# A change to a kernel

A Trainium2 kernel in raw Bass. Each change is traced through the code before it is run; then its result is given, and at the end why.

## The kernel

This version passes the check below. Parts that the changes do not touch are left out, as marked.

~~~python
import concourse.bass as bass
import numpy as np
from concourse import mybir
from collections import namedtuple
from contextlib import ExitStack
F32 = mybir.dt.float32
BF16 = mybir.dt.bfloat16
F16 = mybir.dt.float16
I32 = mybir.dt.int32
U32 = mybir.dt.uint32
U8 = mybir.dt.uint8
ALU = mybir.AluOpType
ACT = mybir.ActivationFunctionType
AX = mybir.AxisListType
B, CH, IMG = 8, 3, 64
S, D = 256, 192
T = B * S
P = 128
# ... lines 19 to 21 left out
EMB = 64
H = 12
# ... lines 24 to 26 left out
E, FF = 8, 768
# ... lines 28 to 32 left out
PADDED = 3
AHEAD = 8
class Chain:
    def __init__(self, eng, sem, turn=None, each=0):
        self.eng, self.sem, self.n, self.turn, self.each = eng, sem, 0, turn, each
    def link(self, ins):
        self.n += 1
        ins.then_inc(self.sem, 1)
        self.eng.wait_ge(self.sem, self.n if self.turn is None else self.turn * self.each + self.n)
    def end(self):
        assert self.n == self.each
class Core:
    def __init__(self, nc, ctx):
        self.nc, self.ctx, self.sems, self.kept, self.done = nc, ctx, [], [], []
        self.h = self.sb("h", [P, NT, D], F32)
        self.ident = self.sb("ident", [P, P], F32)
        self.ident16 = self.sb("ident16", [P, P], F16)
        self.identb = self.sb("identb", [P, P], BF16)
        self.stats = self.sb("stats", [P, NT, 6], F32)
        self.scale = self.sb("scale", [P, 6], F32)
# ... lines 53 to 55 left out
    def sb(self, name, shape, dt=F32, ctx=None, side="left"):
        return (ctx or self.ctx).enter_context(self.nc.sbuf_tensor(name, shape, dt, side=side))
    def ps(self, name, shape, dt=F32, ctx=None):
        return (ctx or self.ctx).enter_context(self.nc.psum_tensor(name, shape, dt))
    def sem(self, name):
        self.sems.append(self.nc.alloc_semaphore(name))
        return self.sems[-1]
    def lasting(self, name):
        self.kept.append(self.nc.alloc_semaphore(name))
# ... lines 65 to 72 left out
    def reuse_semaphores(self, last=False):
# ... lines 74 to 78 left out
MATRICES = ("m0_w1", "m0_w2", "m1_w1", "m1_w2", "sh_w1", "sh_w2")
class Weigher:
    def __init__(self, c, a, tag, first, last, ctx, buffers=3, stage=None, places=None, pieces=None, early=0, shared=0):
        self.c, self.a, self.first, self.last = c, a, first, last
# ... lines 83 to 93 left out
        rows, width = src.shape
        return self.places[self.place[n]][0:rows, 0:width], src, self.c.peaks[0:rows, m, e:e + 1]
    def load(self, sp, first=0, last=None):
# ... lines 97 to 105 left out
        src, _, out = self.piece(n)
# ... lines 107 to 109 left out
        src, _, out = self.piece(n)
        self.wait_staged(dve, n)
        self.c.nc.vector.tensor_reduce(out, src, AX.X, ALU.max, apply_absolute_value=True)\
# ... lines 113 to 115 left out
        rows, width = self.a[MATRICES[m]].shape[1:]
# ... lines 117 to 125 left out
        src, _, out = self.in_turn(i, q)
        dve.wait_ge(self.staged[q], i * 16 + 16)
        self.c.nc.vector.tensor_reduce(out, src, AX.X, ALU.max, apply_absolute_value=True)\
# ... lines 129 to 141 left out
        scale, unscale = self.c.scale[:, m], self.c.unscale[:, m]
# ... lines 143 to 147 left out
class Pieces:
    WIDTH = (2 * FF, FC * D)
    COUNT = 2 * E
    DIFFERED = 13
    THIRDS = 3
    PLACE = (0, 1, 2, 0, 1, 2, 0, 3, 4, 5, 1, 2, 0, 3, 4, 5)
# ... lines 154 to 156 left out
        self.room = c.sb("m0_pieces", [P, up + down + 8 * FF], F16, ctx, side="right")
# ... lines 158 to 164 left out
        self.high, self.low, self.framed, self.differed, self.lowered = (
            c.lasting(f"m0_{n}") for n in ("high", "low", "framed", "differed", "lowered"))
# ... lines 167 to 178 left out
        before = [m for m in range(n) if self.PLACE[m] == self.PLACE[n]]
# ... lines 180 to 190 left out
        src, hi, lo, scale = self.piece(n)
        act.wait_ge(self.staged[self.PLACE[n]], 16 * self.PLACE[0:n + 1].count(self.PLACE[n]))
        act.activation(hi, src, ACT.Identity, scale=scale).then_inc(self.high, 1)
    def difference(self, pe, n, banks):
        src, hi, lo, scale = self.piece(n)
# ... lines 196 to 206 left out
        src, hi, lo, scale = self.piece(n)
# ... lines 208 to 211 left out
        src, hi, lo, scale = self.piece(n)
# ... lines 213 to 219 left out
        self.room = c.sb("a0_room", [P, 4, 2 * FF], F32, ctx)
        self.wout = c.sb("a0_wout", [DC, 2, D], BF16, ctx)
        self.sc = c.sb("a0_sc", [P, len(self.NAMES)], F32, ctx)
        self.top = c.sb("a0_top", [P, 8], F32, ctx)
# ... lines 224 to 247 left out
def embed(c, a, scratch, out, proj, xnT, vf, views, scale_of, weigher):
    nc = c.nc
    XS = 4096.0
    EACH = 6
    xn, xs, qk, raw, pad, magic, early, rest = views
    st, sc, top, peak, col, wi = c.stats, proj.sc, proj.top, proj.peak, proj.col, proj.wi
# ... lines 254 to 260 left out
        r0 = rest[:, T + pixels:T + pixels + 2 * B * EMB].rearrange("p (a b f) -> p a b f", a=2, b=B)
        views_of, at = [], 0
        for parts, outer, inner in ((P, 8, B * 12), (P, 2, B * 48), (P, B, 8 * 12), (P, B, 2 * 48), (DC, 2, B * 64),
                                    (DC, B, P)):
# ... lines 265 to 293 left out
        turned, kept, summed, shifted, planted, mixed, zkept, hkept, fused, measured = (
            c.sem(n) for n in ("tok_turned", "tok_kept", "tok_summed", "tok_shifted", "tok_planted", "tok_mixed",
                               "tok_zkept", "tok_hkept", "tok_fused", "tok_measured"))
        folded, wkept, sown, bkept, zset, crossed, widened, raised = (
            c.sem(f"tok_{n}") for n in ("folded", "wkept", "sown", "bkept", "zset", "crossed", "widened", "raised"))
        lower, upper = c.sem("tok_lower"), c.sem("tok_upper")
        chain = c.sem("tok_chain")
# ... lines 301 to 308 left out
        tiles = c.h[:].rearrange("p (b a) d -> p a b d", a=2)
# ... lines 310 to 753 left out
def attention0(c, a, scratch, out, proj, pieces, held):
    nc = c.nc
    RMAX, RABS = bass.bass_isa.ReduceOp.max, bass.bass_isa.ReduceOp.absmax
    sc, top, peak, room, wout, col = proj.sc, proj.top, proj.peak, proj.room, proj.wout, proj.col
    with ExitStack() as s:
# ... lines 759 to 772 left out
        with ExitStack() as s1:
# ... lines 774 to 801 left out
            NR, COUNT, LAST = 6, B * H * 2, 8
# ... lines 803 to 841 left out
                    c.sem(f"a0m_{n}") for n in ("scored", "read", "chain", "peaked", "reduced", "xrounded", "lifted",
                                                "padded", "rounded", "stored"))
# ... lines 844 to 1144 left out
                        def fetch(i, par):
                            v.tensor_copy(vnow[:, par], vi[:, bass.ds(i * 4 + 2 * par, 2), :]).then_inc(copied, 1)
# ... lines 1147 to 1397 left out
Slot = namedtuple("Slot", "i u b big first owner landed")
# ... lines 1399 to 1401 left out
def experts(c, a, scratch, layer, total_d, prepared=None, following=None, back=None, pieces=None):
    nc = c.nc
    L = f"m{layer}"
    HEAD, TAIL, ROW = P, D - P, 2 * D
    BIG, SMALL = 2 * T // (2 * P), E - 1
    MAXT = BIG + SMALL
    COLS = 2 * BIG + SMALL
    XS, GATE = 4096.0, float(2 ** 14)
    PRODUCTS = ((0, 0), (0, 1), (1, 0))
    SHARE_HIGH, SHARE_LOW = 3276.0, 0.2 * GATE - 3276.0
    NV, PARTS = 4, 3
    xn_d = scratch["xn"]
    W = 2 * FF
    with ExitStack() as s:
# ... lines 1416 to 1422 left out
        token = c.sb(f"{L}_token", [P, COLS], I32, s)
        share = c.sb(f"{L}_share", [P, COLS], F32, s)
        owner = c.sb(f"{L}_owner", [P, MAXT], I32, s)
        b1 = c.sb(f"{L}_b1", [P, E * FC], F32, s) if layer else None
        b2 = c.sb(f"{L}_b2", [P, (E + 1) * D], BF16, s) if layer else None
# ... lines 1428 to 1445 stand in the diff
            early = c.sb(f"{L}_early", [P, 2, NT * D], F32, s1)
            xn = early[:, 0].rearrange("p (t d) -> p t d", t=NT)
            x16 = early[:, 1].bitcast(F16).rearrange("p (t d) -> p t d", t=NT)
            rw = c.sb(f"{L}_rw", [P, 2, E], F32, s1)
            rwp = c.sb(f"{L}_rwp", [P, 2, PARTS, E], BF16, s1)
# ... lines 1451 to 1465 left out
            both = c.sb(f"{L}_both", [P, NT + 1, E], BF16, s1)
            ex = c.sb(f"{L}_ex", [P, NT, E], F32, s1)
            den = c.sb(f"{L}_den", [P, NT], F32, s1)
            halves = c.sb(f"{L}_halves", [P, E], F32, s1)
# ... lines 1470 to 1483 left out
            rhot = (c.sb(f"{L}_rhot", [P, P, 2 * NT], F16, s1)[:] if layer else
                    following.room[:, 0:2 * NT * P].rearrange("p (q m) -> p q m", m=2 * NT))
            tvals = c.sb(f"{L}_tvals", [P, 2 * NT, NV, COLS], F16, s1)
# ... lines 1487 to 1493 stand in the diff
            pl = pm[:, 0, 0:NT * PARTS * E].rearrange("p (t r) -> p t r", t=NT)
            pp = pm[:, 1, 0:(NT + 1) * E].rearrange("p (t e) -> p t e", t=NT + 1)
            pv = pm[:, 1, (NT + 1) * E:(NT + 1) * E + NV * COLS].rearrange("p (v n) -> p v n", v=NV)
# ... lines 1497 to 1510 left out
            (spread, rooted, normed, xhigh, xlow, turned, kept_a, kept_v, stored, rsplit, scored, chain, leveled,
             raised, chosen, placed, marked, listed) = (
                c.sem(f"{L}r_{n}") for n in ("spread", "rooted", "normed", "xhigh", "xlow", "turned", "kept_a", "kept_v",
# ... lines 1514 to 1782 left out
                    def hidden(*ms):
                        for m in ms:
                            if layer:
                                sh.low(dve, m)
# ... lines 1787 to 1930 left out
        with ExitStack() as s1:
# ... lines 1932 to 1939 left out
            lowered, downed = ((c.sem(f"{L}f_{n}0"), c.sem(f"{L}f_{n}1")) for n in ("lowered", "downed"))
# ... lines 1941 to 1946 left out
            with nc.Block(no_gpsimd_drain=True) as block:
# ... lines 1948 to 1989 left out
                def _(pe):
# ... lines 1991 to 2056 left out
                    def load_small(*ms):
                        for m in ms:
                            pe.reg_load(small_of[m], owner[0:1, BIG + m:BIG + m + 1])
# ... lines 2060 to 2065 left out
                    def steps(p0, p1):
                        for p in range(p0, p1):
# ... lines 2068 to 2075 stand in the diff
                        pe.wait_ge(ready, 16 * 2 * E)
                    up(slot(0), expert(slot(0)))
                    turn_rows(slot(1))
                    steps(0, EARLY)
# ... lines 2080 to 2086 left out
                def _(act):
                    experts_of = [act.alloc_register(f"{L}_bias{u}") for u in range(2)] if layer else None
                    def hidden(x):
                        i, u, w = x.i, x.u, 2 * P if x.big else P
                        if layer:
                            act.reg_load(experts_of[u], owner[0:1, bass.ds(x.owner, 1)])
                            e = act.snap(experts_of[u], min_val=0, max_val=E - 1)
                        def high_half(n):
                            act.wait_ge(acted, (i * 6 + 3 * u + n + 1) * ACTS)
                            act.activation(hT[:, u, 0, n * 2 * w:(n + 1) * 2 * w], pu[:, u, n, 0:2 * w], ACT.Identity,
                                           scale=unit[:, 1:2]).then_inc(hhigh, 1)
                        for n in range(3):
                            act.wait_ge(upped, i * 6 + 3 * u + n + 1)
                            if layer:
                                for q in range(2):
                                    act.activation(pu[:, u, n, q * w:(q + 1) * w], pu[:, u, n, q * w:(q + 1) * w],
                                                   ACT.Relu, bias=b1[:, bass.ds(e * FC + 2 * n + q, 1)],
                                                   scale=unit[:, 0:1]).then_inc(acted, 1)
                            else:
                                act.activation(pu[:, u, n, 0:2 * w], pu[:, u, n, 0:2 * w], ACT.Gelu_apprx_tanh,
                                               scale=unit[:, 0:1]).then_inc(acted, 1)
                            if n == 0:
                                act.wait_ge(downed[u], i)
                            else:
                                high_half(n - 1)
                        high_half(2)
                    for p in range(EARLY):
                        hidden(slot(p))
# ... lines 2115 to 2121 stand in the diff
                def _(dve):
                    v = nc.vector
                    def rows(x):
# ... lines 2125 to 2130 left out
                    def hidden(x):
                        i, u, w = x.i, x.u, 2 * P if x.big else P
                        for n in range(3):
                            third = slice(n * 2 * w, (n + 1) * 2 * w)
                            dve.wait_ge(hhigh, i * 6 + 3 * u + n + 1)
                            last = v.scalar_tensor_tensor(hT[:, u, 1, third], pu[:, u, n, 0:2 * w], unit[:, 1:2],
                                                          hT[:, u, 0, third], ALU.mult, ALU.subtract)
                        last.then_inc(lowered[u], 1)
# ... lines 2139 to 2166 left out
class Shared:
    XS = 4096.0
# ... lines 2169 to 2189 left out
        self.py = c.ps("sh_py", [P, 2, 512], F32, ctx)
# ... lines 2191 to 2224 left out
        parts = Chain(pool, self.split).link
        bias, mine, own, scale = self.bb[:, 0:D], self.bb[:, D:D + 1], self.bb[:, D + 1:D + 2], self.bb[:, D + 2:]
# ... lines 2227 to 2234 left out
        src, dst, scale = self.matrices[i]
# ... lines 2236 to 2238 left out
        src, dst, scale = self.matrices[i]
# ... lines 2240 to 2281 left out
    def high(self, act, m):
        n, q = m // FC, m % FC
        act.wait_ge(self.acted, m + 1)
        if n == 1 and q == 0:
            act.wait_ge(self.wlow, 2)
        if n >= 3 and q == 0:
            act.wait_ge(self.downed, 4 * (n - 2))
        act.activation(self.hT[n % 3][:, 0, q, :], self.pu[:, m % 4, :], ACT.Identity, scale=self.hidden_scale)\
           .then_inc(self.hhigh, 1)
    def low(self, dve, m):
        n, q = m // FC, m % FC
        dve.wait_ge(self.hhigh, m + 1)
        self.nc.vector.scalar_tensor_tensor(self.hT[n % 3][:, 1, q, :], self.pu[:, m % 4, :], self.hidden_scale,
                                            self.hT[n % 3][:, 0, q, :], ALU.mult, ALU.subtract).then_inc(self.hlow, 1)
# ... lines 2296 to 2300 left out
class Halves:
    WIDTH = (2 * FF, FC * D)
    COUNT, FRONT, RAW, PARTS = 2 * E, 7, 4, 3
    def __init__(self, c, a, scratch, ctx):
        self.c, self.a, self.scratch = c, a, scratch
        self.raw = c.sb("hv_raw", [P, self.RAW, 2 * FF], F32, ctx)
        self.parts = c.sb("hv_parts", [P, self.PARTS, 2, 2 * FF], F16, ctx)
        self.fetched = [c.sem(f"hv_fetched{i}") for i in range(self.RAW)]
        self.put = [c.sem(f"hv_put{i}") for i in range(self.PARTS)]
        self.highs, self.scaled, self.lowered = (c.sem(f"hv_{n}") for n in ("highs", "scaled", "lowered"))
    def tiles(self, n):
        w = self.WIDTH[n % 2]
        return (self.raw[:, n % self.RAW, 0:w], self.parts[:, n % self.PARTS, :, 0:w],
                self.c.scale[:, 2 + n % 2:3 + n % 2])
    def fetch(self, sp, n):
        if n >= self.COUNT:
            return
        if n >= self.RAW:
            sp.wait_ge(self.lowered, n - self.RAW + 1)
        sp.dma_start(self.tiles(n)[0], self.a["m1_w2" if n % 2 else "m1_w1"][n // 2])\
          .then_inc(self.fetched[n % self.RAW], 16)
    def high(self, act, n):
        raw, parts, scale = self.tiles(n)
        act.wait_ge(self.fetched[n % self.RAW], 16 * (n // self.RAW + 1))
        if n >= self.PARTS:
            self.wait_put(act, n - self.PARTS)
        act.activation(parts[:, 0, :], raw, ACT.Identity, scale=scale).then_inc(self.highs, 1)
    def scale(self, act, n):
        raw, parts, scale = self.tiles(n)
        act.wait_ge(self.highs, n + 1)
        act.activation(raw, raw, ACT.Identity, scale=scale).then_inc(self.scaled, 1)
    def low(self, pool, n):
# ... lines 2333 to 2338 stand in the diff
                     self.tiles(n)[1]).then_inc(self.put[n % self.PARTS], 16)
    def wait_put(self, eng, n):
        eng.wait_ge(self.put[n % self.PARTS], 16 * (n // self.PARTS + 1))
class Folded:
    PARTS = 3
    KS = PARTS * HD1
    def __init__(self, c, a, ctx):
        self.c, self.a = c, a
        self.wa = c.sb("a1_wa", [DC, 2, 3, D + 1], F32, ctx)
        self.pm = c.sb("a1_pm", [DC, 2, 3, DK], F32, ctx)
        self.wb = c.sb("a1_wb", [DC, 2, DK], F32, ctx)
# ... lines 2350 to 2356 stand in the diff
        self.top = c.sb("a1_top", [P, 3], F32, ctx)
        wsc = c.sb("a1_wsc", [P, 4], F32, ctx)
        self.wscale, self.wunscale, self.vscale, self.sscale = (wsc[:, i:i + 1] for i in range(4))
    COUNT = 16 * 7
    def signals(self):
        (self.loaded, self.cleared, self.folded, self.wpeaked, self.wreduced, self.wscaled, self.wfolded, self.whigh,
         self.wlow, self.copied, self.chain) = (
            self.c.sem(f"a1f_{n}") for n in ("loaded", "cleared", "folded", "peaked", "reduced", "scaled", "back",
# ... lines 2365 to 2371 left out
    def copies(self, part, m):
        rows = DC + m
# ... lines 2374 to 2379 left out
    def fold(self, pe, pq):
# ... lines 2381 to 2393 left out
    def high(self, act, pq):
        act.wait_ge(self.folded, 3)
        act.activation(self.wo[0:DK, :], pq[0:DK, 2, 0:D], ACT.Copy).then_inc(self.wfolded, 1)
        act.wait_ge(self.wscaled, 1)
        for m in range(2):
            act.activation(self.wc1[0:DC + m, 0, m, :], pq[0:DC + m, m, 0:3 * DK], ACT.Identity,
                           scale=self.wscale[0:DC + m]).then_inc(self.whigh, 1)
        act.wait_ge(self.cleared, 1)
        for m in range(2):
            act.wait_ge(self.whigh, m + 1)
            act.activation(self.triple(0, m), self.copies(0, m), ACT.Copy).then_inc(self.copied, 1)
        act.wait_ge(self.wfolded, 1)
        act.wait_ge(self.copied, 4)
# ... lines 2407 to 2410 left out
    def low(self, dve, pq):
        v = self.c.nc.vector
        link = Chain(dve, self.chain).link
        wscale, wunscale = self.wscale, self.wunscale
        link(v.memset(self.top[:], 0.0))
        for m in range(2):
            dve.wait_ge(self.folded, m + 1)
            last = v.tensor_reduce(self.top[0:DC + m, m:m + 1], pq[0:DC + m, m, 0:3 * DK], AX.X, ALU.max,
                                   apply_absolute_value=True)
        link(last)
        v.tensor_reduce(self.top[:, 2:3], self.top[:, 0:2], AX.X, ALU.max).then_inc(self.wpeaked, 1)
        dve.wait_ge(self.wreduced, 1)
        link(v.tensor_scalar(wscale, wscale, 2.0 ** -40, None, ALU.max))
        link(v.tensor_scalar(wunscale.bitcast(I32), wscale.bitcast(I32), 0x7F800000, None, ALU.bitwise_and))
        link(v.tensor_scalar(wunscale, wunscale, 2.0 ** -14, None, ALU.mult))
        v.reciprocal(wscale, wunscale).then_inc(self.wscaled, 1)
        dve.wait_ge(self.wscaled, 1)
        v.tensor_scalar(self.vscale, wunscale, 1.0 / 4096.0, None, ALU.mult)
        v.tensor_scalar(self.sscale, wunscale, wunscale, 2.0 ** 20 / float(HD1) ** 0.5, ALU.mult, ALU.mult)
        link(v.tensor_scalar(self.mask[:], self.mask[:], wscale, wscale, ALU.mult, ALU.mult))
        for m in range(2):
            dve.wait_ge(self.whigh, m + 1)
            v.scalar_tensor_tensor(self.wc1[0:DC + m, 1, m, :], pq[0:DC + m, m, 0:3 * DK], wscale[0:DC + m],
                                   self.wc1[0:DC + m, 0, m, :], ALU.mult, ALU.subtract).then_inc(self.wlow, 1)
        dve.wait_ge(self.cleared, 1)
        for m in range(2):
            dve.wait_ge(self.wlow, m + 1)
            v.tensor_copy(self.triple(1, m), self.copies(1, m)).then_inc(self.copied, 1)
        dve.wait_ge(self.copied, 4)
def attention1(c, a, scratch, weights, back):
    nc = c.nc
    PARTS = 3
    KS = PARTS * HD1
    VW = HD1 + 1
    COLS = 4 * 32
    XS, DOWN, ROW = 4096.0, 2.0 ** -22, float(2 ** 15)
    PRODUCTS = ((0, 0), (0, 1), (1, 0))
    GROUPS = H // 4
    wo, rowc, mask, wch, wc1 = weights.wo, weights.rowc, weights.mask, weights.wch, weights.wc1
    vscale, sscale = weights.vscale, weights.sscale
    with ExitStack() as s:
        vv = c.sb("a1_vv", [P, NT, GROUPS * (COLS + VW)], F32, s)
        cx = c.sb("a1_cx", [P, NT, H, HD1], F32, s)
        halves = Halves(c, a, scratch, s)
# ... lines 2455 to 2460 left out
        with ExitStack() as s1:
            qs = c.sb("a1_qs", [P, GROUPS, T], F16, s1)
            ks = c.sb("a1_ks", [P, GROUPS, T], F16, s1)
            with ExitStack() as s2:
# ... lines 2465 to 2483 left out
                with nc.Block(no_gpsimd_drain=True) as block:
# ... lines 2485 to 2623 left out
                    def _(dve):
                        v = nc.vector
                        link = Chain(dve, chain).link
                        def measure(q):
                            quarter = range(4 * q, 4 * q + 4)
# ... lines 2629 to 2681 left out
                        weigher.offer(dve)
# ... lines 2683 to 2693 stand in the diff
                def put_rows(sp, part):
                    t0, t1 = (img * S for img in SPANS[part])
                    sp.dma_start(rows_d[:, t0:t1], rows[:, t0:t1]).then_inc(moved, 16)
                def take_rows(sp, part):
# ... lines 2698 to 2771 stand in the diff
                                        nc.tensor.matmul(pa[:, j, hh, qt * P:(1 + 2 * qt) * P],
# ... lines 2773 to 2819 stand in the diff
                flat = c.sb("a1_flat", [P, 2, S], F32, s2)
                inv = c.sb("a1_inv", [P, 2, 2, 4, GROUPS], F32, s2)
                pb = c.ps("a1_pb", [P, 2, HG, 512], F32, s2)
                pc = c.ps("a1_pc", [P, 2, 2, S], F32, s2)
# ... lines 2824 to 2834 stand in the diff
                            j, img = n % 2, n // UNITS
                            at0 = img * S
                            if n % UNITS == 0 and img in (0, LATE):
                                pe.wait_ge(sent[0 if img == 0 else 1], 16 * 4)
                            pe.wait_ge(raised[j], n // 2)
                            for kt in range(2):
                                for hh in range(HG):
# ... lines 2842 to 2857 stand in the diff
                            pe.wait_ge(raised[n % 2], n // 2 + 1)
                            if n % UNITS == 0 and img >= 2:
                                pe.wait_ge(taken, 2 * (img - 1))
                            for kt in range(2):
                                for hh in range(HG):
                                    h = HG * (n % UNITS) + hh
                                    r0 = 32 * (h % 4)
                                    last = nc.tensor.matmul(pc[r0:r0 + 32, img % 2, 0, kt * P:S],
# ... lines 2866 to 2869 left out
                        def turn_context(img):
# ... lines 2871 to 2874 left out
                            last.then_inc(turned, 1)
                        score(0)
                        score(1)
                        for n in range(UNITS * B):
# ... lines 2879 to 2885 stand in the diff
                    def _(act):
                        scale = act.alloc_register("a1_scale")
                        act.reg_load(scale, sscale[0:1, :].bitcast(I32))
                        for n in range(UNITS * B):
                            act.wait_ge(scored, n + 1)
                            if n >= 4:
                                act.wait_ge(mixed, n - 3)
                            act.activation(e[:, n % 4], pb[:, n % 2, :, 0:3 * P], ACT.Exp, scale=scale)\
                               .then_inc(raised[n % 2], 1)
# ... lines 2895 to 2904 stand in the diff
                            for t in range(2):
# ... lines 2906 to 2914 left out
        with ExitStack() as s1:
# ... lines 2916 to 2918 left out
            turned, kept, multiplied, added, oneset, measured = (
                c.sem(f"a1o_{n}") for n in ("turned", "kept", "multiplied", "added", "oneset", "measured"))
# ... lines 2921 to 2956 left out
def program(nc, a, out, scratch):
    with ExitStack() as ctx:
        c = Core(nc, ctx)
        split = ExitStack()
# ... lines 2961 to 2973 left out
        c.reuse_semaphores(last=True)
def interpolation(n_in, n_out):
    pos = np.clip((np.arange(n_out, dtype=np.float32) + np.float32(0.5)) * np.float32(n_in / n_out)
                  - np.float32(0.5), 0, n_in - 1).astype(np.float32)
    low = np.floor(pos).astype(np.int32)
    high = np.minimum(low + 1, n_in - 1)
# ... lines 2980 to 2984 left out
def layout(i):
    bfloat16 = np.dtype("bfloat16")
# ... lines 2987 to 3029 left out
    cols = 2 * big + small
# ... lines 3031 to 3041 left out
    pm = np.stack([i["L1_attn_P_q"], i["L1_attn_P_k"], i["L1_attn_P_v"]], 1)
    f["pm"] = pm.reshape(2, DC, 3, DK).transpose(1, 0, 2, 3)
    f["wb"] = i["L1_attn_W_back"].T.reshape(2, DC, DK).transpose(1, 0, 2)
# ... lines 3045 to 3052 stand in the diff
    rowc[:, 1] = (row // HD1 == 1) * 2.0 ** -22
    rowc[:, 3] = (row // HD1 == 3) * -(2.0 ** 15)
# ... lines 3055 to 3061 stand in the diff
    from concourse.bass_utils import run_bass_kernel_spmd as run
    nc = bacc.Bacc("TRN2", target_bir_lowering=False, num_devices=1)
    arrays = {f"in_{k}": v for k, v in layout({k: np.asarray(v) for k, v in inputs.items()}).items()}
    a = {k[3:]: nc.dram_tensor(k, v.shape, mybir.dt.from_np(v.dtype), kind="ExternalInput").ap()
         for k, v in arrays.items()}
    scratch = {k: nc.dram_tensor(f"{k}_d", shape, dt).ap() for k, (shape, dt) in SCRATCH.items()}
# ... lines 3068 to 3071 left out
~~~

## The check

Each version is built for the chip and then run in the instruction-level simulator with its race detector on. The run must end, and the outputs must be finite and agree with the reference within bounds. A version can fail by a data race, a semaphore race, a deadlock, NaN or inf, wrong values, a read of memory that it has not written, or a refusal by the build. The simulator fills memory that was never written with NaN and refuses most reads of bytes that still belong to an earlier tile. The race detector takes semaphore waits and drains, with what follows from them, as order. Queue order serves between TensorE's matmuls and transposes, except in the row-tile case below; on another engine it does not order a compute instruction's write after an earlier compute instruction's read, whatever the distance. It also counts as data races, when nothing orders them, two engines on one PSUM bank and 32-partition quadrant, reads included; two matmuls from different row tiles of one tiling mode into one bank and quadrant; and two Pool instructions in which different Q7 cores both read or both write the same 16 partitions, the cores being counted from each operand's start partition. A wait on an engine's compute instruction covers its earlier compute instructions. Most reads of SBUF or PSUM bytes last written under another tensor's name are refused, padding included.

## Change 1, to the kernel above

~~~diff
--- before.py
+++ after.py
@@ -1428,18 +1428,16 @@
         ones = c.sb(f"{L}_ones", [P, P], BF16, s) if layer else None
         xg = c.sb(f"{L}_xg", [P, 4, 2, ROW], F16, s)
         got = [c.sem(f"{L}f_got{b}") for b in range(4)]
-        EARLY = SMALL - 1
+        EARLY = SMALL
         BEFORE = [len(range(b, EARLY, 4)) for b in range(4)]
         def in_group(k, n):
             b = (EARLY + n) % 4
-            return Slot(k * 2 + (EARLY // 2 + n // 2), n % 2, b, True, k * 8 + 2 * n, k * 4 + n,
+            return Slot(k * 2 + (EARLY + n) // 2, (EARLY + n) % 2, b, True, k * 8 + 2 * n, k * 4 + n,
                         k * 32 + (32 * (1 + n // 4) + 16 * BEFORE[b]))
         def slot(p):
             if EARLY <= p < EARLY + BIG:
                 return in_group((p - EARLY) // 4, (p - EARLY) % 4)
-            m = p if p < EARLY else EARLY
-            before = len(range(p % 4, p, 4)) * 16 + 16 * sum(EARLY <= x < EARLY + BIG for x in range(p % 4, p, 4))
-            return Slot(p // 2, p % 2, p % 4, False, 2 * BIG + m, BIG + m, before + 16)
+            return Slot(p // 2, p % 2, p % 4, False, 2 * BIG + p, BIG + p, p // 4 * 16 + 16)
         based = c.sem(f"{L}_based")
         with ExitStack() as s1:
             stage = None if layer else c.sb(f"{L}_stage", [P, W], F32, s1)
@@ -1487,7 +1485,7 @@
             numbers = (c.sb(f"{L}_numbers", [P, P, 2 * NT], F16, s1)[:] if layer else
                        early[:, 0, 0:P * NT].bitcast(F16).rearrange("p (q m) -> p q m", m=2 * NT))
             numbered = c.sem(f"{L}r_numbered")
-            listf = c.sb(f"{L}_listf", [P, 2, COLS], F32, s1)
+            listf = ex[:].rearrange("p t e -> p (t e)")[:, 0:2 * COLS].rearrange("p (a n) -> p a n", a=2)
             pu = c.ps(f"{L}_pus", [P, 4, 512], F32, s1)
             pm = c.ps(f"{L}_pms", [P, 2, 512], F32, s1)
             ptx = pu[:].rearrange("p a b -> p (a b)").bitcast(F16).rearrange("p (a b) -> p a b", a=4)
@@ -2068,8 +2066,8 @@
                             step(*(slot(q) if q < MAXT else None for q in range(p, p + 3)))
                             if p < 2:
                                 load_small(2 * p + 2, 2 * p + 3)
-                            if p == MAXT - 3:
-                                load_small(EARLY)
+                            if p == 2:
+                                load_small(6)
                     load_small(0, 1)
                     turn_rows(slot(0))
                     if layer:
@@ -2115,7 +2113,6 @@
                     with act.Fori(0, BIG // 4) as k:
                         for n in range(4):
                             hidden(in_group(k, n))
-                    hidden(slot(MAXT - 1))
                     if following:
                         following.high(act, pq)
                 @block.vector
@@ -2333,6 +2330,14 @@
         raw, parts, scale = self.tiles(n)
         pool.wait_ge(self.scaled, n + 1)
         self.c.nc.gpsimd.tensor_tensor(parts[:, 1, :], raw, parts[:, 0, :], ALU.subtract).then_inc(self.lowered, 1)
+    def split(self, dve, n):
+        raw, parts, scale = self.tiles(n)
+        dve.wait_ge(self.fetched[n % self.RAW], 16 * (n // self.RAW + 1))
+        self.wait_put(dve, n - self.PARTS)
+        self.c.nc.vector.tensor_scalar(parts[:, 0, :], raw, scale, None, ALU.mult).then_inc(self.highs, 1)
+        dve.wait_ge(self.highs, n + 1)
+        self.c.nc.vector.scalar_tensor_tensor(parts[:, 1, :], raw, scale, parts[:, 0, :], ALU.mult, ALU.subtract)\
+            .then_inc(self.lowered, 1)
     def store(self, sp, n):
         sp.wait_ge(self.lowered, n + 1)
         sp.dma_start(self.scratch["w2h" if n % 2 else "w1h"][n // 2].rearrange("p (r w) -> p r w", r=2),
@@ -2350,7 +2355,7 @@
         self.wp = c.sb("a1_wp", [DC, 2, D], F32, ctx)
         self.wo = c.sb("a1_wo", [DK + 1, D], F32, ctx)
         self.rowc = c.sb("a1_rowc", [P, 4], F32, ctx)
-        self.mask = c.sb("a1_mask", [P, 5, P], BF16, ctx)
+        self.mask = c.sb("a1_mask", [P, 2, 4, P], BF16, ctx)
         self.room = c.sb("a1_room", [P, 8 * H * 32 + 12 * DK], F16, ctx)
         self.wch = self.room[0:DC + 1, 0:8 * H * 32].rearrange("p (w k r h d) -> p w k r h d", w=2, k=2, r=2, h=H)
         self.wc1 = self.room[0:DC + 1, 8 * H * 32:].rearrange("p (w k d) -> p w k d", w=2, k=2)
@@ -2683,11 +2688,10 @@
                         weigher.scales(dve, link)
                         dve.wait_ge(kept, 8 * GROUPS)
             with ExitStack() as s2:
-                neg = c.sb("a1_neg", [P, B, 2, H], F32, s2)
-                parts = c.sb("a1_parts", [P, B, 2, 4, PARTS, GROUPS], F16, s2)
-                rows = c.sb("a1_rows", [PARTS * H, T], F16, s2)
+                parts = c.sb("a1_parts", [P, B, 2, 4, GROUPS], F16, s2)
+                rows = c.sb("a1_rows", [H, T], F16, s2)
                 rows_d = scratch["rows"]
-                LATE = 5
+                LATE = 4
                 SPANS = ((0, LATE), (LATE, B))
                 sent = (c.sem("a1r_sent0"), c.sem("a1r_sent1"))
                 moved = c.sem("a1r_moved")
@@ -2698,74 +2702,91 @@
                     t0, t1 = (img * S for img in SPANS[part])
                     sp.wait_ge(moved, 16 * (part + 1))
                     for j in range(4):
-                        n = j * PARTS * GROUPS
-                        sp.dma_start(qs[32 * j + KS:32 * j + KS + PARTS, :, t0:t1],
-                                     rows_d[n:n + PARTS * GROUPS, t0:t1].rearrange("(r g) t -> r g t", r=PARTS))\
+                        sp.dma_start(qs[32 * j + KS:32 * j + KS + 1, :, t0:t1],
+                                     rows_d[j * GROUPS:(j + 1) * GROUPS, t0:t1].unsqueeze(0))\
                           .then_inc(sent[part], 16)
                 def diagonal(bank):
                     return bank.rearrange("p (x c) -> p x c", c=S)[:, :, 0:P]
-                masks = mask[:, 0:1, :].to_broadcast([P, 2, P])
+                def forbid(bank, r0, major, b):
+                    rows32, cols = slice(r0, r0 + 32), slice(32 * b, 32 * (b + 1))
+                    return nc.tensor.matmul(diagonal(bank)[:, :, cols], mask[rows32, major, b, :],
+                                            c.identb[rows32, rows32].unsqueeze(1).to_broadcast([32, 2, 32]),
+                                            start=False, stop=(b == 3))
+                low = c.sb("a1_low", [P, 2, 2, 4, 3 * P], F16, s2)
+                fold = c.sb("a1_fold", [P, 2, 2, 4, 2, P // 2], F16, s2)
+                ALL = GROUPS * B
+                LAST = ALL // 2 - 1
+                lowered, folded, found, kept = (
+                    c.sem(f"a1m_{n}") for n in ("lowered", "folded", "found", "kept"))
+                def beside(tile, j):
+                    return tile[0:H, j, 0:2, 3 * P:512].bitcast(F16)
+                def turn_maxima(pe, tile, j, img):
+                    pe.wait_ge(found, GROUPS * (img + 2))
+                    for i in range(2):
+                        for t in range(2):
+                            last = nc.tensor.transpose(beside(tile, j)[:, i, t * P:(t + 1) * P],
+                                                       parts[:, img + i, t].rearrange("p j g -> p (j g)"), c.ident16[:])
+                    return last
+                def keep_maxima(tile, j, img):
+                    nc.vector.tensor_copy(rows[:, img * S:(img + 2) * S].rearrange("r (i c) -> r i c", i=2),
+                                          beside(tile, j)).then_inc(kept, 1)
+                def narrow(dve, p):
+                    dve.wait_ge(lowered, 2 * p + 2)
+                    both = low[:, p % 2]
+                    nc.vector.tensor_tensor(both[:, :, :, P:2 * P], both[:, :, :, P:2 * P], both[:, :, :, 2 * P:3 * P],
+                                            ALU.max).then_inc(folded, 1)
+                def halve(dve, p):
+                    dve.wait_ge(folded, 3 * p + 1)
+                    both = low[:, p % 2, :, :, 0:2 * P].rearrange("p u h (t c) -> p (u h) t c", t=2)
+                    nc.vector.tensor_tensor(fold[:, p % 2].rearrange("p u h t c -> p (u h) t c"),
+                                            both[:, :, :, 0:P // 2], both[:, :, :, P // 2:P], ALU.max)\
+                      .then_inc(folded, 1)
+                def quarter(dve, p):
+                    dve.wait_ge(folded, 3 * p + 2)
+                    both = fold[:, p % 2].rearrange("p u h t c -> p (u h t) c")
+                    nc.vector.tensor_tensor(both[:, :, 0:P // 4], both[:, :, 0:P // 4], both[:, :, P // 4:P // 2],
+                                            ALU.max).then_inc(folded, 1)
+                def maxima(dve, n):
+                    p, img, g = n // 2, n // GROUPS, n % GROUPS
+                    dve.wait_ge(folded, 3 * p + 3)
+                    nc.vector.tensor_reduce(parts[:, img, :, :, g],
+                                            fold[:, p % 2, n % 2, :, :, 0:P // 4].rearrange("p h t c -> p t h c"),
+                                            AX.X, ALU.max, negate=True).then_inc(found, 1)
                 with ExitStack() as s3:
+                    spare = c.sb("a1_spare", [1, 1], F16, s3)
                     pa = c.ps("a1_pa", [P, 2, 4, 512], F32, s3)
-                    scored, chain, split, turned, kept, pchain, warm = (
-                        c.sem(f"a1m_{n}") for n in ("scored", "chain", "split", "turned", "kept", "pchain", "warm"))
-                    read = (c.sem("a1m_read0"), c.sem("a1m_read1"))
-                    LAST = [GROUPS * img1 - 1 for _, img1 in SPANS]
-                    HOMES = (1 - LAST[0] % 2, 0)
-                    def bank(part):
-                        img0, img1 = SPANS[part]
-                        return pa[0:PARTS * H, HOMES[part]].rearrange("r a b -> r (a b)").bitcast(F16)[
-                            :, 0:(img1 - img0) * S]
+                    scored, warm = (c.sem(f"a1m_{n}") for n in ("scored", "warm"))
+                    TURNS = {16: 0, 17: 2}
                     with nc.Block(no_gpsimd_drain=True) as block:
-                        def split_maxima(eng, g, link, part):
-                            img0, img1 = SPANS[part]
-                            n = LAST[part]
-                            eng.wait_ge(read[n % 2], n // 2 + 1)
-                            eng.wait_ge(read[(n - 1) % 2], (n - 1) // 2 + 1)
-                            top = neg[:, img0:img1].rearrange("p b t (g j) -> p (b t) g j", j=4)
-                            def third(r):
-                                return parts[:, img0:img1, :, :, r, :].rearrange("p b t j g -> p (b t) g j")
-                            link(g.tensor_scalar(neg[:, img0:img1], neg[:, img0:img1], 1.0 / ROW, None, ALU.mult))
-                            for r in range(2):
-                                link(g.tensor_copy(third(r), top))
-                                link(g.tensor_tensor(top, top, third(r), ALU.subtract))
-                            g.tensor_copy(third(2), top).then_inc(split, 1)
                         @block.sync
                         def _(sp):
-                            for n in range(Halves.FRONT - 1, Halves.COUNT):
-                                halves.store(sp, n)
-                                halves.fetch(sp, n + 4)
-                                if n == Halves.COUNT - 4:
-                                    sp.wait_ge(kept, 1)
-                                    put_rows(sp, 0)
-                                if n == Halves.COUNT - 3:
-                                    take_rows(sp, 0)
+                            halves.store(sp, Halves.FRONT - 1)
+                            halves.fetch(sp, Halves.FRONT + 3)
+                            sp.wait_ge(kept, 2)
+                            put_rows(sp, 0)
+                            take_rows(sp, 0)
                         @block.scalar
                         def _(act):
-                            for n in range(Halves.FRONT, Halves.COUNT):
-                                halves.high(act, n)
-                                halves.scale(act, n)
-                                if n == Halves.COUNT - 4:
-                                    t0, t1 = (img * S for img in SPANS[0])
-                                    act.wait_ge(turned, 1)
-                                    act.activation(rows[:, t0:t1], bank(0), ACT.Copy).then_inc(kept, 1)
-                            act.wait_ge(kept, 2)
-                            act.activation(parts[0:1, 0, 0, 0, 0, 0:1], neg[0:1, 0, 0, 0:1], ACT.Exp)\
-                               .then_inc(warm, 1)
+                            for n in range(ALL):
+                                act.wait_ge(scored, n + 1)
+                                if n >= 4:
+                                    act.wait_ge(folded, 3 * (n // 2 - 2) + 2)
+                                act.activation(low[:, n // 2 % 2, n % 2], pa[:, n % 2, :, 0:3 * P], ACT.Copy,
+                                               scale=1.0 / ROW).then_inc(lowered, 1)
+                            act.wait_ge(found, 1)
+                            act.activation(spare[:], parts[0:1, 0, 0, 0, 0:1], ACT.Exp).then_inc(warm, 1)
                             act.wait_ge(warm, 1)
                         @block.gpsimd
                         def _(pool):
-                            for n in range(Halves.FRONT - 1, Halves.COUNT):
-                                if n == Halves.COUNT - 5:
-                                    split_maxima(pool, nc.gpsimd, Chain(pool, pchain).link, 0)
-                                halves.low(pool, n)
+                            halves.low(pool, Halves.FRONT - 1)
                         @block.tensor
                         def _(pe):
                             def score(n):
                                 j, img, g = n % 2, n // GROUPS, n % GROUPS
-                                pe.wait_ge(read[j], n // 2)
-                                if n == LAST[0] + 5:
-                                    pe.wait_ge(kept, 1)
+                                if n >= 2:
+                                    pe.wait_ge(lowered, n - 1)
+                                if n - 2 in TURNS:
+                                    pe.wait_ge(kept, TURNS[n - 2] // 2 + 1)
                                 for qt in range(2):
                                     for hh in range(4):
                                         r0, at0 = 32 * hh, img * S
@@ -2773,47 +2794,29 @@
                                                          qs[r0:r0 + KS, g, at0 + qt * P:at0 + (qt + 1) * P],
                                                          ks[r0:r0 + KS, g, at0:at0 + P * (qt + 1)],
                                                          start=(qt == 0), stop=False)
-                                for hh in range(4):
-                                    last = nc.tensor.matmul(diagonal(pa[:, j, hh]), c.identb[:], masks,
-                                                            start=False, stop=True)
+                                for b in range(4):
+                                    for hh in range(4):
+                                        last = forbid(pa[:, j, hh], 32 * hh, 0, b)
+                                if n in TURNS:
+                                    last = turn_maxima(pe, pa, j, TURNS[n])
                                 last.then_inc(scored, 1)
-                            def turn_maxima(part):
-                                img0, img1 = SPANS[part]
-                                pe.wait_ge(split, part + 1)
-                                if part == 0:
-                                    pe.wait_ge(read[HOMES[0]], (LAST[0] + 3) // 2 + 1)
-                                for k, t in enumerate(range(2 * img0, 2 * img1)):
-                                    last = nc.tensor.transpose(
-                                        bank(part)[:, k * P:(k + 1) * P],
-                                        parts[:, t // 2, t % 2].rearrange("p j r g -> p (j r g)"), c.ident16[:])
-                                last.then_inc(turned, 1)
-                            for n in range(GROUPS * B):
+                            for n in range(ALL):
                                 score(n)
-                                if n == LAST[0] + 4:
-                                    turn_maxima(0)
-                            turn_maxima(1)
                         @block.vector
                         def _(dve):
-                            v = nc.vector
-                            link = Chain(dve, chain).link
-                            def maxima(n):
-                                j, img, g = n % 2, n // GROUPS, n % GROUPS
-                                dve.wait_ge(scored, n + 1)
-                                for qt in range(2):
-                                    last = v.tensor_reduce(
-                                        neg[:, img, qt, 4 * g:4 * g + 4], pa[:, j, :, qt * P:(1 + 2 * qt) * P],
-                                        AX.X, ALU.max, negate=True)
-                                last.then_inc(read[j], 1)
-                            def keep_maxima(part):
-                                t0, t1 = (img * S for img in SPANS[part])
-                                dve.wait_ge(turned, part + 1)
-                                v.tensor_copy(rows[:, t0:t1], bank(part)).then_inc(kept, 1)
-                            for n in range(GROUPS * B):
-                                maxima(n)
-                            dve.wait_ge(split, 1)
-                            split_maxima(dve, v, link, 1)
-                            keep_maxima(1)
-                            dve.wait_ge(kept, 2)
+                            for p in range(LAST):
+                                if p == 8:
+                                    for n, img in TURNS.items():
+                                        dve.wait_ge(scored, n + 1)
+                                        keep_maxima(pa, n % 2, img)
+                                narrow(dve, p)
+                                if p >= 1:
+                                    maxima(dve, 2 * p - 2)
+                                halve(dve, p)
+                                if p >= 1:
+                                    maxima(dve, 2 * p - 1)
+                                quarter(dve, p)
+                            dve.wait_ge(folded, 3 * LAST)
                 HG = 3
                 UNITS = H // HG
                 e = c.sb("a1_e", [P, 4, HG, 3 * P], F32, s2)
@@ -2824,11 +2827,16 @@
                 scored, mixed, copied, turned, inverted, taken = (
                     c.sem(f"a1c_{n}") for n in ("scored", "mixed", "copied", "turned", "inverted", "taken"))
                 raised = (c.sem("a1c_raised0"), c.sem("a1c_raised1"))
+                REST = {6: 4, 7: 6}
                 with nc.Block(no_gpsimd_drain=True) as block:
                     @block.sync
                     def _(sp):
+                        sp.wait_ge(kept, 4)
                         put_rows(sp, 1)
                         take_rows(sp, 1)
+                        for n in range(Halves.FRONT, Halves.COUNT):
+                            halves.store(sp, n)
+                            halves.fetch(sp, n + 4)
                     @block.tensor
                     def _(pe):
                         def score(n):
@@ -2837,21 +2845,21 @@
                             if n % UNITS == 0 and img in (0, LATE):
                                 pe.wait_ge(sent[0 if img == 0 else 1], 16 * 4)
                             pe.wait_ge(raised[j], n // 2)
+                            if n - 2 in REST:
+                                pe.wait_ge(kept, REST[n - 2] // 2 + 1)
                             for kt in range(2):
                                 for hh in range(HG):
                                     h = HG * (n % UNITS) + hh
                                     r0, g = 32 * (h % 4), h // 4
                                     nc.tensor.matmul(pb[:, j, hh, 2 * kt * P:(2 + kt) * P],
-                                                     ks[r0:r0 + KS + PARTS, g, at0 + kt * P:at0 + (kt + 1) * P],
-                                                     qs[r0:r0 + KS + PARTS, g, at0 + kt * P:at0 + S],
+                                                     ks[r0:r0 + KS + 1, g, at0 + kt * P:at0 + (kt + 1) * P],
+                                                     qs[r0:r0 + KS + 1, g, at0 + kt * P:at0 + S],
                                                      start=(kt == 0), stop=False)
                             for b in range(4):
                                 for hh in range(HG):
-                                    r0 = 32 * ((HG * (n % UNITS) + hh) % 4)
-                                    last = nc.tensor.matmul(
-                                        diagonal(pb[:, j, hh])[:, :, 32 * b:32 * (b + 1)], mask[r0:r0 + 32, 1 + b, :],
-                                        c.identb[r0:r0 + 32, r0:r0 + 32].unsqueeze(1).to_broadcast([32, 2, 32]),
-                                        start=False, stop=(b == 3))
+                                    last = forbid(pb[:, j, hh], 32 * ((HG * (n % UNITS) + hh) % 4), 1, b)
+                            if n in REST:
+                                last = turn_maxima(pe, pb, j, REST[n])
                             last.then_inc(scored, 1)
                         def mix(n):
                             img = n // UNITS
@@ -2879,7 +2887,7 @@
                             if n + 2 < UNITS * B:
                                 score(n + 2)
                             mix(n)
-                            if n % UNITS == 0 and n > 0:
+                            if n % UNITS == 2 and n > UNITS:
                                 turn_context(n // UNITS - 1)
                         turn_context(B - 1)
                     @block.scalar
@@ -2895,10 +2903,25 @@
                     @block.vector
                     def _(dve):
                         v = nc.vector
+                        piece = Halves.COUNT - B + 1
+                        narrow(dve, LAST)
+                        maxima(dve, ALL - 4)
+                        halve(dve, LAST)
+                        maxima(dve, ALL - 3)
+                        quarter(dve, LAST)
+                        maxima(dve, ALL - 2)
+                        maxima(dve, ALL - 1)
+                        for n in range(Halves.FRONT, piece):
+                            halves.split(dve, n)
+                        for n, img in REST.items():
+                            dve.wait_ge(scored, n + 1)
+                            keep_maxima(pb, n % 2, img)
                         for img in range(B):
                             j = img % 2
                             dve.wait_ge(mixed, UNITS * (img + 1))
                             v.tensor_copy(flat[:, j, :], pc[:, j, 0, :]).then_inc(copied, 1)
+                            if img < B - 1:
+                                halves.split(dve, piece + img)
                             dve.wait_ge(turned, img + 1)
                             rows_of = pc[:, j, 1, :].rearrange("p (t j x) -> p t j x", t=2, j=4)[:, :, :, 0:GROUPS * VW]\
                                 .rearrange("p t j (u d) -> p t j u d", u=GROUPS)
@@ -3045,8 +3068,8 @@
     f["wp"] = i["L1_attn_W_proj"].reshape(2, DC, D).transpose(1, 0, 2)
     f["bproj"] = i["L1_attn_b_proj"][None]
     future = np.triu(np.full((P, P), -1e4 * HD1 ** 0.5 * 2.0 ** -20), 1)
-    by_column = [np.tile(future[32 * b:32 * (b + 1)], (4, 1)) for b in range(4)]
-    f["mask"] = np.stack([future, *by_column], 1).astype(bfloat16)
+    f["mask"] = np.stack([np.stack([np.tile(m[32 * b:32 * (b + 1)], (4, 1)) for b in range(4)], 1)
+                          for m in (future.T, future)], 1).astype(bfloat16)
     row = np.arange(P) % 32
     rowc = np.zeros((P, 4), np.float32)
     rowc[:, 0] = (row // HD1 == 2) * 2.0 ** -22
@@ -3055,7 +3078,7 @@
     f["rowc"] = rowc
     return {k: np.ascontiguousarray(v) for k, v in f.items()}
 OUT_SHAPE = (T + 2 * P, D)
-SCRATCH = {"rows": ((36, T), F16), "qk": ((2 * D, T), BF16), "qk0": ((2 * D, PADDED * S), F32), "xn": ((T + 2 * P, 2 * D), F16), "h": ((T + 2 * P, D), F32),
+SCRATCH = {"rows": ((H, T), F16), "qk": ((2 * D, T), BF16), "qk0": ((2 * D, PADDED * S), F32), "xn": ((T + 2 * P, 2 * D), F16), "h": ((T + 2 * P, D), F32),
            "w1h": ((E, P, 4 * FF), F16), "w2h": ((E, P, 2 * FC * D), F16)}
 def kernel(**inputs):
     import concourse.bacc as bacc
~~~

### Trace

1. Hunks in order.
 - experts: `EARLY` 6→7 (E=8, SMALL=7), `in_group` u and index, `slot`; no trailing small slot.
 - experts: `listf` becomes a view of `ex`.
 - pe/act: `load_small(6)` at p == 2; the trailing `hidden(slot(MAXT - 1))` goes.
 - Halves: new `split` on Vector.
 - Folded: mask [P,5,P] → [P,2,4,P].
 - attention1: `neg` goes, `parts` and `rows` shrink, `LATE` 5→4; `low`, `fold`, `spare` are new; semaphores lowered, folded, found, kept.
 - First block: ACT copies scores to f16 `low`; DVE folds them. Second block: the DVE tail, `split`, `REST`, stores.
 - layout: mask; SCRATCH rows (12, T).

2. Slots. BIG = 2T/(2P) = 4096/256 = 16, MAXT = 23. `in_group(0,0)`: b = 7%4 = 3, index 7//2 = 3, u = 1. p=7 needs p//2 = 3, u = 1: equal. n=1: index 4, u 0; n=3: index 5, u 0. k=1, n=0: 2+3 = 5, u 1, which is p=11: 5, 1. The last one, k=3, n=3: 6+5 = 11, u 0, p=22: 11, 0. BEFORE = b0: 0,4 → 2; b1: 1,5 → 2; b2: 2,6 → 2; b3: 3 → 1. Landed for p=7 is 16·(k·2+2·1)... the printed form is `k * 32 + 32 * (1 + n // 4) + 16 * BEFORE[b]`: 32+16 = 48. A big slot gathers 2 pieces of 16, and slot 3 gave 16: 48. p=11: 80 = 32+48. For p<7, `p // 4 * 16 + 16`: p=4 gives 32. All agree.

3. `downed[u]` waits use i. With u alternating by p, each u sees i slots before it: p=22 has i=11, u=0, and slots 0,2..20 are 11. Does the loop register form agree? `k * 2 + (EARLY + n) // 2` stays linear in k and u is constant per n. Closed.

4. `load_small`: (0,1) first, p=0 → 2,3, p=1 → 4,5, p=2 → 6. `steps(0, EARLY)` covers p=2, and step(2) handles slots 2..4; slot 6 is reached at step(4) at the earliest. `small_of[6]` must exist; its creation is left out, and `load_small(EARLY)` used index 6 before, so it does exist. Lines 2080 to 2086 and the later steps are left out: the tail `steps` after the loop presumably uses `MAXT` and `EARLY`. The removed `p == MAXT - 3` load served slot 22, which is now big. The PE loop prologue reads slots p+1, p+2 for p=5,6, and slots 7, 8 resolve through `in_group(0, ...)`. The ACT run is EARLY small, then 4 groups of 4 = 23. Closed on printed lines.

5. `listf` over `ex`. ex is [P, NT, E] with NT=16, so 128 floats. COLS = 32+7 = 39, 2·COLS = 78 ≤ 128. ex holds the softmax exponentials; listf is made at the end from `pv`, after `placed` and `marked`. The uses of ex are in unprinted lines, so whether the last ex read precedes it cannot be told. The listing matmul needs the shares in tvals, which derive from ex, so a data path orders the two. Views of one tensor carry one name, so no name refusal arises.

6. Mask. bf16 2·4·128·2 = 2048 B against 1280 B. The layout stack: for m, `np.stack([...4], 1)` gives [128,4,128]; the outer stack at 1 gives [128,2,4,128], major 0 = future.T, major 1 = future. The DMA from in_mask has equal shape if written `self.mask[:]`. In `low`, `v.tensor_scalar(self.mask[:], self.mask[:], ...)` takes a [P,2,4,P] whole view: legal. `forbid`: lhsT = mask[rows32, major, b, :] is K=32, M=128; rhs = identb rows32 broadcast to [32,2,32]. out[m, x, c] = mask[r0+c, major, b, m] = M[32b+c, m]. Major 0 gives future.T[32b+c, m] = future[m, 32b+c]: nonzero where key column > query row m. In the first block partitions are queries and the bank columns are keys, so this is right. Major 1 gives future[32b+c, m]: key m > query 32b+c, with partitions keys. Right.

7. `diagonal(bank)`: bank [128,512] viewed x=2, c=256, taking 0:128: columns 0:128 and 256:384. First block: qt=0 writes 0:128; qt=1 writes `qt*P:(1+2*qt)*P` = 128:384, keys 0:256, so its diagonal lies at 256:384. Right. Second block: kt=0 writes 0:256 (queries 0:256), diagonal 0:128; kt=1 writes 256:384, diagonal 256:384. Right.

8. Row tiles. Score matmuls for hh use rows r0 = 32·hh and write bank hh of j; `forbid(pa[:, j, hh], 32 * hh, ...)` uses the same row tile per bank. Every writer of a bank is one row tile. In the second block hh maps to h%4 = (3·(n%4)+hh)%4, and forbid uses the same expression. Does the next unit's bank j,hh come from another row tile? It waits on `raised`/`lowered`, which cover completion.

9. K sizes. HD1: D=192, H=12 and DK is the projected width. KS = 3·HD1 and KS+3 ≤ 32. rowc column 3 gives every row 3·HD1 ≤ row < 4·HD1 the value -(2^15), and only row KS is read now. The maximum stored is negated (1/ROW)·max. Old: parts = neg/ROW, three f16 thirds. New: low = score/ROW in f16, then max, negated. The score in the exponent becomes s - f16(max/ROW)·ROW, and softmax is invariant to any row constant, since the denominator comes from the same e (VW = HD1+1, a ones column). f16 rounding therefore only shifts the row, provided the shift stays small in exponent units.

10. Size of that shift. `sscale` multiplies the raw score by wunscale²·2^20/√HD1, and the scaled score is the logit. Relative error of f16 is 2^-11 of the maximum, so a logit of 50 shifts by 0.025: harmless. What about overflow of f16? The row maxima were stored as f16 parts /ROW before, so the range of the maxima was acceptable. Masked entries: after scaling by wscale², the mask is -1e4·√HD1·2^-20·wscale² raw, i.e. logit -1e4 once unscaled. Could `low` overflow to -inf? A large negative goes to -inf, and max with -inf discards it: every row has its own diagonal key unmasked. Does the simulator count inf on the way as a fault? Magnitude: q and k operands are f16 halves scaled so weights reach about 2^14..2^15 (wunscale = pow2·2^-14, wscale = 2^14/pow2). mask raw = 1e4·√HD1/2^20·2^28/pow2² = 1e4·2.8·256/pow2² ≈ 7e6/pow2²; after 1/32768 about 218/pow2². For that to exceed 65504, pow2² must be < 1/300, so pow2 < 0.058. With top = max|W| of folded weights, pow2 as the power-of-two floor could be about 0.1 to 0.5; at 1/16 the value is 56000, at 1/32 about 224000, an overflow. HD1 is not printed and neither are the drawn weights. Is f16 underflow a concern? A logit of 1 in raw units is √HD1·2^28/(2^20·pow2²) = 700/pow2², over 2^15 it is 0.02/pow2²; normal f16. A masked -inf would be in ACT's output, on the way; this cannot be settled from printed lines. Folded weights are products of a [192→DK] chain.

11. Query side of the first block: partitions of `low` [P,2,2,4,384]. Columns 0:128 are qt=0, 128:384 are qt=1 with 256 keys. `narrow`: 128:256 = max(128:256, 256:384). Now 0:128 t=0, 128:256 t=1. `halve`: low[:, p%2, :, :, 0:256] is [p,u,h,256], split "p u h (t c) -> p (u h) t c": u and h strides are 1536 and 384 with 4·384 = 1536, so they merge. fold [.., u,h,t,64], [P, 8, 2, 64], 4-D with the partition: legal. `quarter`: fold[:, p%2] merges (u h t) = 16 by 64, max of 0:32 and 32:64. `maxima`: fold[.., 0:32] "p h t c -> p t h c", reduce X, output parts[:, img, :, :, g] is [P,2,4]. parts is [P,B,2,4,GROUPS], GROUPS=3. Shapes agree. Row order for rows: "p j g" → j·3+g, matching take_rows `rows_d[j * GROUPS:(j + 1) * GROUPS]`, unsqueezed [1,3,t]. Destination qs[1 row, 3, t]: [1,3,1024], equal.

12. Partner accumulators: tensor_reduce max to f16 output and `tensor_tensor` max f16 are exact; for a reduction the low-precision check concerns accumulation by adding, and the earlier code did not reduce to f16. Max loses nothing, so a builder check on max seems unlikely; the Trainium skill does not say.

13. DVE sequence and races. Narrow p waits lowered ≥ 2p+2, in-place with the same element: a read and write of one instruction. halve waits folded ≥ 3p+1. It writes fold[p%2], last read by maxima of p-2. maxima(2(p-2)+1) was issued in iteration p-1 just after halve(p-1). Write after earlier read on DVE needs a wait. halve(p) waits folded ≥ 3p+1, i.e. narrow(p), issued after the maxima(2p-4), maxima(2p-3)=... maxima in iteration p-1 are 2p-4 and 2p-3, both of pair p-2, issued before quarter(p-1) and narrow(p). "A wait on an engine's compute instruction covers its earlier compute instructions": closed. quarter waits halve. maxima waits folded ≥ 3p+3 of its own pair; in iteration p maxima(2p-2) waits 3(p-1)+3 = 3p, quarter(p-1). Good.

14. ACT low reuse: act n writes low[n//2%2, n%2], waits folded ≥ 3(n//2-2)+2 = halve(p-2), which reads 0:256, and narrow before it. n=4: p=2, folded ≥ 2: halve(0). Good. Narrow(p-2) wrote there and precedes halve. Is folded monotone from one engine? DVE alone increments: yes.

15. PE: n≥2 waits lowered ≥ n-1, i.e. act n-2 has read pa[n%2]. n-2 in TURNS: n=18 waits kept ≥ 1, n=19 waits kept ≥ 2. TURNS {16:0, 17:2}: turn at n=16 waits found ≥ 3·(0+2) = 6; n=17 waits found ≥ 3·4 = 12. found counts maxima in order. The wait stands inside score(16) and PE blocks. Is found ≥ 12 reachable with scores up to 16 only at n=17? Maxima up to 11 is pair 5, run in iteration p=6: needs narrow(6), halve(6): lowered ≥ 14, scores 0..13. PE has scored 0..16. Reachable. Before p=8, the DVE at iteration 7 needs lowered 16: scores 0..15. Then p==8 waits scored ≥ 17, keep, scored ≥ 18, keep. PE: score(16) wants found ≥ 6, fine. score(17) waits lowered ≥ 16, fine. Then score(18) waits lowered ≥ 17 and kept ≥ 1. ACT n=16 waits folded ≥ 3·6+2 = 20: halve(6), done. No cycle.

16. Turn bytes. `beside(tile, j)` = tile[0:12, j, 0:2, 384:512] bitcast f16 → [12, 2, 256], bank columns 384:512 beside the scores at 0:384. Transposes: input [128, 12] to output [12,128] f16, identity ident16. PE-transpose clears has_written bits over the bank in the quadrant, after the group is over (forbid b=3 stop). Data kept. The ACT n=16 read of banks 0,1 covers columns 0:384 after scored ≥ 17; DVE keep_maxima reads columns 384:512 of banks 0 and 1, partitions 0..11, also after scored ≥ 17. These are two engines on one bank and quadrant. What orders them? ACT reads pa[:, 0, :, 0:384] at n=16; DVE at p=8 waits only `scored ≥ 17` then reads pa[0:12, 0, 0:2, 384:512]. DVE's waits before: folded waits its own; lowered ≥ 16 from narrow(7) covers act 0..15, not act 16. Narrow(8), which waits lowered ≥ 18, comes after keep_maxima. ACT n=16 waits scored ≥ 17 and folded ≥ 20, nothing on kept. So ACT's read of pa bank (0,0),(0,1), quadrant 0 and DVE's read are unordered.

17. Is there an indirect order? DVE wait for n=17: scored ≥ 18 requires PE score(17), which waits lowered ≥ 16 (act 15), not 17. So keep_maxima(pa, 0, 0) waits scored ≥ 17 only, and keep for tile 1 waits scored ≥ 18; act 17 reads tile 1 after scored ≥ 18. Neither is ordered. The detector counts two engines on one PSUM bank and 32-partition quadrant, reads included, and the skill's PSUM page records that ScalarE-read with VectorE-read collides on the chip. With `scored` ≥ 17 met, both engines may start together. Does another wait separate them? `folded ≥ 20` is met earlier and `kept` is not awaited by ACT. The race stands.

18. The same in the second block: REST {6:4, 7:6}, DVE keep_maxima(pb, n%2) after scored ≥ 7, 8; ACT reads pb[:, 0, :, 0:384] at n=6 after scored ≥ 7. Not ordered either, though DVE's `split` work comes before. PE's turn at n=6 waits found ≥ 18, n=7 found ≥ 24, served by DVE's opening tail.

19. Other places. `split` for n=7: waits fetched, `wait_put(n-3)`; writes highs ≥ n+1 = 8, and highs stood at 7: good. `lowered` in `Halves` n+1 fine. sp.fetch(n+4) waits lowered n+1, covering scale reads of raw. Before the stores, sp waits kept ≥ 4, and kept needs split 7..8 done: piece = 16-8+1 = 9; split(7) waits put(4), and split(8) waits put(5), stored earlier. Fetch 8..10 were issued already. No cycle. spare tile [1,1] F16 is written only.

20. Weighing: the deadlock, order and shape questions closed; the f16 overflow of masked scores stays open but unproven. The unordered ACT and DVE reads of pa's banks at n=16 and 17, held by `scored` alone, break the bank rule in the first attention1 block. The forecast is a data race, a PSUM bank conflict.

Verdict before the run: it fails with a data race (chance of passing: 12 in 100).

### Result

The version failed with a data race.

~~~text
PsumBankConflict: PSUM bank conflict (core 0): DVE READ(a1_pa) and the earlier Activation READ(a1_pa) both use PSUM bank 0, partitions 0-31, and nothing orders them: the earlier instruction is Activation instruction #682 and engine DVE is only synchronized with Activation instructions through #681.
Prior Instruction I-8671 : ACT Activation wait:S[a1m_folded]>=20 out=[dt.float16@a1_low_set:[[6144, 128], [1, 1536]]] in=[dt.float32@a1_pa_set:[[4096, 128], [512, 4], [1, 384]], 0, 0.000030517578125, 0] func=ActivationFunctionType.Copy  update:S[a1m_lowered]++1
Current Instruction I-9391 : DVE TensorCopy wait:S[a1m_scored]>=17 out=[dt.float16@a1_rows_set:[[2048, 12], [1, 512]]] in=[dt.float16@a1_pa_set+768:[[8192, 12], [1024, 2], [1, 256]]]  update:S[a1m_kept]++1
~~~

## Trying a fix

Step 16 found it. Activation #682 is ACT's copy for n=16, and DVE's `keep_maxima` waits only `scored` >= 17, while `narrow` has covered ACT through #681. A repair can put DVE after ACT's same-tile read at 16 and 17, and likewise at `REST`'s 6 and 7, which step 18 names.

~~~diff
--- before.py
+++ after.py
@@ -2809,4 +2809,5 @@
                                     for n, img in TURNS.items():
                                         dve.wait_ge(scored, n + 1)
+                                        dve.wait_ge(lowered, n + 1)
                                         keep_maxima(pa, n % 2, img)
                                 narrow(dve, p)
@@ -2916,4 +2917,5 @@
                         for n, img in REST.items():
                             dve.wait_ge(scored, n + 1)
+                            dve.wait_ge(raised[n % 2], n // 2 + 1)
                             keep_maxima(pb, n % 2, img)
                         for img in range(B):
~~~

`lowered` >= 17 and 18 need only `folded` >= 20, already reached by `halve(6)`. `raised` >= 4 for each parity needs `mixed` >= 3 or 4, and PE mixes through 5 before `score(8)` waits for `kept`. No cycle appears. ACT's next read of each tile follows PE's `kept` wait. No space is added. What could still fail lies later: values, range of `low`, or an experts hunk resting on left-out lines. Chance of passing: 76 in 100.

The patched version passed the check.

The pass confirms that the two `lowered` waits close the reported conflict and that no deadlock follows; the patched version was not run on a chip. The two `raised` waits were not tested alone. "need only `folded` >= 20" is too narrow: ACT also waits `scored` ≥ 17 and 18, which DVE awaits just before. The patch cures the fault, giving up only the overlap of ACT's and DVE's reads of one tile.

## Why change 1 failed

The deciding rule is the check's: two engines on one bank and quadrant conflict, reads and disjoint columns included. The PSUM page of the Trainium skill says the same. Before the change DVE alone read the scores; ACT copied part 0 from a tile whose scores PE knew to be read, and PE refilled it only after `kept`.

A chip would likely be harmed (not run). One `scored` increment releases both reads, and that page measured ScalarE-read against VectorE-read in one bank and quadrant as raising `PSUM_COLLISION` on 20/20 executes, with mostly wrong data.

The trace in hindsight. Steps 16 and 17 decided it. One sentence of step 8 is false: "Every writer of a bank is one row tile" leaves out `turn_maxima`, whose transposes read all 128 partitions of `parts` and write banks that the 32-row `forbid` matmuls also write. That is not two row tiles of one tiling mode, and the patched version keeps such transposes in `pa` and `pb`, so the slip did not touch the verdict. Step 18's last sentence is half false: the first block's maxima already bring `found` to 20, so `found` >= 18 at n=6 is met before the second block, and only `found` >= 24 at n=7 needs DVE's opening tail. This too leaves the verdict alone.

Step 18's second fault, DVE reading `pb` beside ACT's Exp at n=6 and 7, was not reached by the first run. By the printed waits it is real, and the patched version orders it through `raised`.

The pass answers, for the simulator and these inputs, step 10's doubt whether overflow would fail the check and step 12's question about max into f16, since both forms remain. Step 10 used an unprinted HD1 and guessed weights. Steps 4 and 5 partly rested on left-out lines.

To carry over. When data is parked in unused columns of a PSUM bank that another engine reads, check that the two readers are ordered with each other for that bank and quadrant. A shared wait on the TensorE producer orders neither reader against the other.
